# A change to a kernel

A Trainium2 kernel in raw Bass. Each change is traced through the code before it is run; then its result is given, and at the end why.

## The inputs

The reference program's inputs, by name, type and shape:

~~~text
x: float32 [32, 128, 128]
ctx_1024: float32 [32, 128, 128]
L0_attn_ddlerp_w: float32 [128, 128]
L0_attn_mix_r: float32 [128]
L0_attn_mix_k: float32 [128]
L0_attn_mix_v: float32 [128]
L0_attn_mix_g: float32 [128]
L0_attn_mix_w: float32 [128]
L0_attn_r_w: float32 [128, 128]
L0_attn_k_w: float32 [128, 128]
L0_attn_v_w: float32 [128, 128]
L0_attn_g_w: float32 [128, 128]
L0_attn_w_w: float32 [128, 128]
L0_attn_out_w: float32 [128, 128]
L0_attn_gn_weight: float32 [128]
L0_attn_gn_bias: float32 [128]
L0_xattn_wq_w: float32 [128, 1024]
L0_xattn_wq_b: float32 [1024]
L0_xattn_wk_w: float32 [128, 1024]
L0_xattn_wk_b: float32 [1024]
L0_xattn_wv_w: float32 [128, 1024]
L0_xattn_wv_b: float32 [1024]
L0_xattn_mk: float32 [1, 128, 1024]
L0_xattn_mv: float32 [1, 128, 1024]
L0_xattn_wo_w: float32 [1024, 128]
L0_xattn_wo_b: float32 [128]
L0_ffn_router_w: float32 [8, 128]
L0_ffn_w1: float32 [8, 512, 128]
L0_ffn_b1: float32 [8, 512]
L0_ffn_w2: float32 [8, 128, 512]
L0_ffn_b2: float32 [8, 128]
L1_attn_mask: int32 [2, 256]
L1_attn_Wq: float32 [128, 128]
L1_attn_Wk: float32 [128, 128]
L1_attn_Wv: float32 [128, 128]
L1_attn_gq: float32 [8]
L1_attn_bq: float32 [8]
L1_attn_gk: float32 [8]
L1_attn_bk: float32 [8]
L1_attn_Wo: float32 [128, 128]
L1_attn_bo: float32 [128]
L1_xattn_W_proj: float32 [128, 128]
L1_xattn_b_proj: float32 [128]
L1_ffn_weight: float32 [128, 128]
L1_ffn_bias: float32 [128]
L1_ffn_delta_w: float32 [128, 4]
L1_ffn_delta_act: float32 [1]
~~~

## The kernel

This version passes the check below. Parts that the changes do not touch are left out, as marked.

~~~python
from contextlib import ExitStack
import concourse.bass as bass
from concourse import mybir
F32 = mybir.dt.float32
BF16 = mybir.dt.bfloat16
U32 = mybir.dt.uint32
I32 = mybir.dt.int32
ALU = mybir.AluOpType
ACT = mybir.ActivationFunctionType
AX = mybir.AxisListType
D = 128
T = 128
SEQS = 32
GS = 4
# ... lines 15 to 17 left out
DH = D // H
DK = 64
# ... lines 20 to 26 left out
NEG = -1e30
EXP_MHALF = 0.6065306597126334
LN2 = 0.6931471805599453
ROUND = 1.5 * 2.0 ** 23
BLK = 32
NB = D // BLK
def bcast(ap, axis, n):
    shape = list(ap.shape)
    shape.insert(axis, n)
    return ap.unsqueeze(axis).to_broadcast(shape)
KEPT_SEMS = ("ld_a", "ld_b", "ld_m")
SEMS = (
    "su_set", "su_dve", "su_act", "su_pe",
    "in_x", "in_ctx", "in_ctxT", "in_ctP", "st_r", "st_v", "rep_r0", "rep_r1", "rep_v0", "rep_v1", "st_out",
    "ln_st", "ln_mv", "ln_ve", "ln_rs",
    "a_xn", "b_xn", "c_xn", "d_xn", "e_xn", "f_xn", "b_xtp", "c_xtp", "d_xtp", "e_xtp",
    "b_xt", "c_xt", "d_xt", "e_xt",
# ... lines 44 to 50 stand in the diff
    "f_xq", "f_tp", "f_t", "f_mm", "f_yb", "f_y",
)
def decoder(nc, d):
    ctx = ExitStack()
    with ctx:
        def sb(name, shape, dt=F32):
            return ctx.enter_context(nc.sbuf_tensor(name, shape, dt))
        S = {n: ctx.enter_context(nc.semaphore(n)) for n in SEMS}
        nums = [s.num for s in S.values()]
        for n in KEPT_SEMS:
            S[n] = ctx.enter_context(nc.semaphore(n))
        assert max(nums) - min(nums) == len(nums) - 1
        all_sems = range(min(nums), max(nums) + 1)
        P = ctx.enter_context(nc.psum_tensor("P", [128, 8, 512], F32))
        ident = sb("ident", [128, 128])
        identb = sb("identb", [128, 128], BF16)
        maskf = sb("maskf", [128, 2, 128])
# ... lines 68 to 70 left out
        mhalf = sb("mhalf", [128, GS])
# ... lines 72 to 83 left out
        wo = sb("wo", [128, 8, 128])
        rw = sb("rw", [128, E])
        w1 = sb("w1", [128, E * FC, 128])
        b1 = sb("b1", [128, E * FC])
        w2 = sb("w2", [128, E * FC, 128])
        b2 = sb("b2", [E, 128])
        wD = sb("wD", [128, 3 * 128])
        wDo = sb("wDo", [128, 128])
        gbqk = sb("gbqk", [128, 4])
        wE = sb("wE", [128, 128])
        bias4 = sb("bias4", [128, 4, 128])
        wf = sb("wf", [128, 128])
        wqT = sb("wqT", [128, 128])
        dlt = sb("dlt", [128, 5])
        sfac = sb("sfac", [128, 5])
        pol = sb("pol", [128, 5])
        xin = sb("xin", [128, GS, 128])
        ctk = sb("ctk", [128, GS, 128])
        ctT = sb("ctT", [128, N])
        x = sb("x", [128, GS, 128])
        xn = sb("xn", [128, GS, 128])
        xT = sb("xT", [128, N])
        st = sb("st", [128, 2, GS, 6])
        mvs = sb("mvs", [128, 2, GS, 2])
        ve = sb("ve", [128, 2, GS])
        rstd = sb("rstd", [128, 2, GS])
        big1 = sb("big1", [128, 8, N])
        big2 = sb("big2", [128, 8, N])
        big3 = sb("big3", [128, 8, N])
        QT, KT, V = big1, big2, big3
        Vt = V[:, :, :].rearrange("p a n -> p (a n)").rearrange("p (b n) -> p b n", b=GS)
        hT = big1[:, :, :].rearrange("p (e c) n -> p e c n", e=2)
        R8, KV = big2, big3
        lerp = sb("lerp", [128, 5, N])
        aw = sb("aw", [128, 8, N])
        kM = aw[:, 0:4, :].rearrange("p a n -> p (a n)").rearrange("p (b h n) -> p b h n", b=2, h=8)
        XS = sb("XS", [128, GS, T + 1])
        vm = sb("vm", [128, GS, 4, 128])
        pr = sb("pr", [128, 3, 1024])
        ptS = sb("ptS", [128, 2, 1024])
        oT = sb("oT", [128, 2, 8, 128])
        nm = sb("nm", [128, 3, 8])
        rs = sb("rs", [128, 3, 8])
        ri = sb("ri", [128, 3, 8])
        hn_m = sb("hn_m", [128, 128])
        hn_v = sb("hn_v", [128, 128])
# ... lines 130 to 146 left out
        xnA = lerp[:, 0, :].rearrange("p (b n) -> p b n", b=GS)
        xTb = lerp[:, 2, :]
        ctP = lerp[:, 4, :]
        xf = lerp[:, 3, :].rearrange("p (b n) -> p b n", b=GS)
# ... lines 151 to 153 left out
        def link(eng, ins):
            dve_steps[0] += 1
            ins.then_inc(S["dve"], 1)
            eng.wait_ge(S["dve"], dve_steps[0])
        def quantise_parts(eng, dst, src, n, factor):
            nb = n * NB
            v = [t[:, 0:n, :].rearrange("p b (k c) -> p (b k) c", c=BLK) for t in (q1, q2, q3)]
            s = src.rearrange("p b (k c) -> p (b k) c", c=BLK)
            o = dst.rearrange("p b (k c) -> p (b k) c", c=BLK)
            am, sc, rc = amax[:, 0:nb], scl[:, 0:nb], rscl[:, 0:nb]
            def scale():
                link(eng, nc.vector.tensor_reduce(am, s, AX.X, ALU.max, apply_absolute_value=True))
                link(eng, nc.vector.tensor_scalar(am, am, 1e-30, None, ALU.max))
                link(eng, nc.vector.tensor_scalar(sc.bitcast(U32), am.bitcast(U32), 0x7F800000, None,
                                                  ALU.bitwise_and))
                if n == 1:
                    link(eng, nc.vector.tensor_tensor(sc, sc, factor, ALU.mult))
# ... lines 171 to 194 stand in the diff
            k = s % 2
            for b in seqs:
                nc.vector.bn_stats(st[:, k, b, :], src[:, b, :]).then_inc(S["ln_st"], 1)
            for b in seqs:
                dve.wait_ge(S["ln_st"], GS * s + b + 1)
                nc.vector.bn_aggr(mvs[:, k, b, :], st[:, k, b, :]).then_inc(S["ln_mv"], 1)
            for b in seqs:
                dve.wait_ge(S["ln_mv"], GS * s + b + 1)
                nc.vector.tensor_scalar(ve[:, k, b:b + 1], mvs[:, k, b, 1:2], LN_EPS, None, ALU.add)\
                  .then_inc(S["ln_ve"], 1)
        def ln_pow(pool, s, seqs):
            for b in seqs:
                pool.wait_ge(S["ln_ve"], GS * s + b + 1)
                nc.gpsimd.tensor_tensor(rstd[:, s % 2, b:b + 1], ve[:, s % 2, b:b + 1], mhalf[:, b:b + 1], ALU.pow)\
                  .then_inc(S["ln_rs"], 1)
        def ln_tails(dve, s, seqs, src, dst, done):
            k = s % 2
            for b in seqs:
                dve.wait_ge(S["ln_rs"], GS * s + b + 1)
                nc.vector.tensor_scalar(dst[:, b, :], src[:, b, :], mvs[:, k, b, 0:1], rstd[:, k, b:b + 1],
                                        ALU.subtract, ALU.mult).then_inc(S[done], 1)
        ALL = range(GS)
        def layer_norm(dve, s, src, dst, done):
            ln_heads(dve, s, ALL, src)
            ln_tails(dve, s, ALL, src, dst, done)
        def inv_sqrt(dve, v, y, t):
            link(dve, nc.vector.tensor_scalar(t.bitcast(I32), v.bitcast(I32), 1, None,
                                              ALU.arith_shift_right))
            link(dve, nc.vector.tensor_scalar(y.bitcast(I32), t.bitcast(I32), -1.0, float(0x5F3759DF),
                                              ALU.mult, ALU.add))
            for _ in range(3):
                link(dve, nc.vector.scalar_tensor_tensor(out=t, in0=y, scalar=-0.5, in1=y,
                                                         op0=ALU.mult, op1=ALU.mult))
                link(dve, nc.vector.tensor_tensor(t, t, v, ALU.mult))
                link(dve, nc.vector.scalar_tensor_tensor(out=y, in0=t, scalar=1.5, in1=y,
                                                         op0=ALU.add, op1=ALU.mult))
        def head_norm(dve, dst, sq, src, g, eps):
# ... lines 232 to 235 left out
            link(dve, nc.vector.tensor_reduce(m3, src, AX.X, ALU.add))
            link(dve, nc.vector.tensor_scalar(m, m, 1.0 / DH, None, ALU.mult))
            link(dve, nc.vector.tensor_tensor(dst, src, bcast(m3, 3, DH), ALU.subtract))
            link(dve, nc.vector.tensor_tensor(sq, dst, dst, ALU.mult))
# ... lines 240 to 242 left out
            return nc.vector.tensor_tensor(dst, dst, bcast(y3, 3, DH), ALU.mult)
        def xn_transposes(pe, stage, bank):
            pe.wait_ge(S[stage + "_xn"], GS)
            for b in range(GS):
                m = nc.tensor.transpose(P[:, bank, b * T:(b + 1) * T], xn[:, b, :], ident[:, :])
            m.then_inc(S[stage + "_xtp"], 1)
        def xn_channel(act, stage, bank, dst):
            act.wait_ge(S[stage + "_xtp"], 1)
            nc.scalar.copy(dst, P[:, bank, :]).then_inc(S[stage + "_xt"], 1)
# ... lines 252 to 257 left out
        def a_tensor_norm(pe):
            pe.wait_ge(S["a_xn"], GS)
            for b in range(GS):
                m = nc.tensor.transpose(a_bank(0)[:, b * T:(b + 1) * T], xnA[:, b, :], ident[:, :])
            m.then_inc(S["a_pe"], 1)
        def a_tensor_dd(pe):
            pe.wait_ge(S["a_read"], 1)
            nc.tensor.matmul(a_bank(1), wA[:, 0, :], XS[:, :, 0:T], start=True, stop=True).then_inc(S["a_pe"], 1)
        def a_tensor_mix(pe, i):
            a_use(pe, 2 + i)
            pe.wait_ge(S["a_lerp"], i + 1)
            nc.tensor.matmul(a_bank(2 + i), wA[:, 1 + i, :], lerp[:, i, :], start=True,
                             stop=True).then_inc(S["a_pe"], 1)
        def a_tensor_g(pe):
            a_use(pe, 6)
            pe.wait_ge(S["a_lerp"], 5)
            for b in range(GS):
                m = nc.tensor.matmul(a_bank(6)[:, b * T:(b + 1) * T], lerp[:, 4, b * T:(b + 1) * T],
                                     wA[:, 5, :], start=True, stop=True)
            m.then_inc(S["a_pe"], 1)
# ... lines 278 to 299 left out
        def a_scalar_norm(act):
            a_got(act, 0)
            nc.scalar.copy(XS[:, :, 1:T + 1], b3(a_bank(0))).then_inc(S["a_read"], 1)
        def a_scalar_dd(act):
            a_got(act, 1)
            nc.scalar.activation(aw[:, 0, :], a_bank(1), ACT.Tanh).then_inc(S["a_read"], 1)
            act.wait_ge(S["a_read"], 2)
            nc.scalar.activation(aw[:, 1, :], aw[:, 0, :], ACT.Tanh, scale=0.5).then_inc(S["a_th"], 1)
        def a_scalar_r(act):
            a_got(act, 2)
            nc.scalar.copy(aw[:, 2, :], a_bank(2)).then_inc(S["a_read"], 1)
        def a_scalar_v(act):
            a_got(act, 3)
            nc.scalar.copy(aw[:, 6, :], a_bank(3)).then_inc(S["a_read"], 1)
        def a_scalar_k(act):
            a_got(act, 4)
            nc.scalar.copy(aw[:, 0, :], a_bank(4)).then_inc(S["a_read"], 1)
        def a_scalar_w(act):
            a_got(act, 5)
            nc.scalar.activation(aw[:, 1, :], a_bank(5), ACT.Tanh, scale=0.5).then_inc(S["a_read"], 1)
        def a_scalar_g(act):
            a_got(act, 6)
            nc.scalar.activation(aw[:, 4, :], a_bank(6), ACT.Tanh, scale=0.5).then_inc(S["a_g"], 1)
            nc.scalar.copy(aw[:, 5, :], a_bank(6)).then_inc(S["a_read"], 1)
        def a_scalar_o(act):
            a_got(act, 7)
            nc.scalar.copy(aw[:, 7, :], a_bank(7)).then_inc(S["a_read"], 1)
        def a_scalar_og(act):
            a_got(act, 8)
            nc.scalar.copy(aw[:, 5, :], a_bank(8)).then_inc(S["a_read"], 1)
        def a_sync(sp, beside_b):
# ... lines 331 to 334 left out
            if beside_b:
                sp.wait_ge(S["b_pv"], B_UNITS)
# ... lines 337 to 353 left out
        def a_vector_factor(dve):
            dve.wait_ge(S["a_th"], 1)
            nc.vector.tensor_scalar(aw[:, 4, :], aw[:, 1, :], -0.5, 0.5, ALU.mult, ALU.add).then_inc(S["a_fac"], 1)
# ... lines 357 to 365 left out
        def a_vector_mix(dve, lo, hi):
            dve.wait_ge(S["a_dif"], 3)
            for i in range(lo, hi):
                nc.vector.scalar_tensor_tensor(out=lerp[:, i, :], in0=aw[:, 3, :], scalar=mix[:, i:i + 1],
                                               in1=aw[:, 4, :], op0=ALU.mult, op1=ALU.add).then_inc(S["a_lerp"], 1)
        def a_vector_decay(dve):
            dve.wait_ge(S["a_read"], 6)
            link(dve, nc.vector.tensor_scalar(aw[:, 1, :], aw[:, 1, :], 0.5 * EXP_MHALF, 0.5 * EXP_MHALF,
                                              ALU.mult, ALU.add))
            nc.vector.memset(b3(aw[:, 1, :])[:, :, 0:1], 0.0).then_inc(S["a_dec"], 1)
            dve.wait_ge(S["a_dec"], 1)
# ... lines 377 to 388 left out
        def a_vector_add(dve, j):
            m = nc.vector.tensor_tensor(aw[:, 3, :], KV[:, 0, :] if j == 1 else aw[:, 3, :], KV[:, j, :], ALU.add)
            if j == DH - 1:
                m.then_inc(S["a_o"], 1)
            else:
                link(dve, m)
        def a_vector_norm(dve):
            dve.wait_ge(S["a_read"], 8)
            o4 = aw[:, 7, :].rearrange("p (b g c) -> p b g c", b=GS, c=DH)
            w4 = aw[:, 2, :].rearrange("p (b g c) -> p b g c", b=GS, c=DH)
            dve.wait_ge(S["st_r"], 16)
            link(dve, head_norm(dve, o4, w4, o4, H, GN_EPS))
            link(dve, nc.vector.tensor_tensor(b3(aw[:, 7, :]), b3(aw[:, 7, :]), bcast(gnw[:, :], 1, GS), ALU.mult))
            link(dve, nc.vector.tensor_tensor(b3(aw[:, 7, :]), b3(aw[:, 7, :]), bcast(gnb[:, :], 1, GS), ALU.add))
            nc.vector.tensor_tensor(aw[:, 4, :], aw[:, 7, :], aw[:, 5, :], ALU.mult).then_inc(S["a_og"], 1)
        def a_vector_out(dve):
            dve.wait_ge(S["a_pe"], 10)
# ... lines 406 to 422 stand in the diff
            for c in range(lo, hi):
                if c >= 6:
                    pe.wait_ge(S["b_q"], c - 1)
                elif c < 4 and beside_c:
                    pe.wait_ge(S["c_acc"], E + c)
                nc.tensor.matmul(P[:, q_bank(c), :], wq[:, c * 128:(c + 1) * 128], xTb, start=True, stop=True)\
                  .then_inc(S["b_qp"], 1)
        def b_tensor_keys(pe, lo, hi):
            for c in range(lo, hi):
                if c >= 2:
                    pe.wait_ge(S["b_k"], c - 1)
                else:
                    pe.wait_ge(S["b_q"], c + 7)
                nc.tensor.matmul(P[:, 6 + c % 2, :], wk[:, c * 128:(c + 1) * 128], ctP, start=True, stop=True)\
                  .then_inc(S["b_kp"], 1)
        VB = {0: 4, 1: 5, 2: 7, 3: 7, 4: 7, 5: 0, 6: 1, 7: 2}
        def b_tensor_values(pe, chunks, before=3):
# ... lines 440 to 446 left out
                  .then_inc(S["b_vp"], 1)
        def b_scalar_keys(act, lo, hi):
            for c in range(lo, hi):
                act.wait_ge(S["b_kp"], c + 1)
                nc.scalar.activation(KT[:, c, :], P[:, 6 + c % 2, :], ACT.Identity, bias=bqk[:, 1, c:c + 1])\
                  .then_inc(S["b_k"], 1)
        def b_scalar_queries(act, lo, hi):
            for c in range(lo, hi):
                act.wait_ge(S["b_qp"], 1 + c)
                nc.scalar.activation(QT[:, c, :], P[:, q_bank(c), :], ACT.Identity, bias=bqs[:, c:c + 1],
                                     scale=DK ** -0.5).then_inc(S["b_q"], 1)
        def b_vector_values(dve, chunks, before=3):
            for c in chunks:
                b, half = c // 2, c % 2
                dve.wait_ge(S["b_vp"], 1 + c if c < 3 else c - 2 + before)
                nc.vector.tensor_tensor(Vt[:, b, half * 512:(half + 1) * 512], P[:, VB[c], :],
                                        bv[:, half * 512:(half + 1) * 512], ALU.add).then_inc(S["b_v"], 1)
# ... lines 464 to 470 stand in the diff
                else:
# ... lines 472 to 480 stand in the diff
                    pe.wait_ge(S["b_exp"], i - 1)
                for cc in range(2):
                    for hh in range(2):
                        bank = P[:, 2 * (i % 2) + hh, :]
                        rows = slice(64 * hh, 64 * hh + 64)
                        q = QT[rows, c0 + cc, b * T:(b + 1) * T]
                        nc.tensor.matmul(bank[:, cc * KEYS:cc * KEYS + T], q, KT[rows, c0 + cc, b * T:(b + 1) * T],
                                         start=True, stop=True)
                        m = nc.tensor.matmul(bank[:, cc * KEYS + T:(cc + 1) * KEYS], q, mkT[rows, c0 + cc, :],
                                             start=True, stop=True)
                m.then_inc(S["b_s"], 1)
            def transposes(i):
                pe.wait_ge(S["b_norm"], i + 1)
                if i == 0:
                    pe.wait_ge(S["b_v"], 3)
                if i >= 1:
                    pe.wait_ge(S["b_pts"], i)
                for h in range(4):
                    for kb in range(2):
                        m = nc.tensor.transpose(P[:, 4 + kb, h * T:(h + 1) * T],
# ... lines 501 to 514 stand in the diff
                        for hh in range(2):
                            head = 2 * (c0 + cc) + hh
                            src = Vt[:, b, head * DK:(head + 1) * DK] if kb == 0 else mv[:, head * DK:(head + 1) * DK]
                            h = 2 * hh + cc
                            m = nc.tensor.matmul(out[64 * hh:64 * hh + 64, cc * T:(cc + 1) * T], src,
                                                 ptS[:, i % 2, (kb * 4 + h) * T:(kb * 4 + h + 1) * T],
# ... lines 521 to 528 stand in the diff
                m.then_inc(S["b_wo"], 1)
            for i in range(B_UNITS + LAG_PV):
                if i < B_UNITS:
                    scores(i)
                u = i - LAG_PV
                if u % 4 == 0 and u >= 4:
                    project(u // 4 - 1)
                if 0 <= i - LAG_PT < B_UNITS:
                    transposes(i - LAG_PT)
                if i >= LAG_PV:
                    values(u)
# ... lines 540 to 562 stand in the diff
                        e = nc.scalar.activation(pr[:, i % 3, h * KEYS:(h + 1) * KEYS],
                                                 P[:, 2 * (i % 2) + h // 2, (h % 2) * KEYS:(h % 2 + 1) * KEYS],
                                                 ACT.Exp, bias=nm[:, i % 3, h:h + 1],
                                                 accum_out=rs[:, i % 3, h:h + 1])
                    e.then_inc(S["b_exp"], 1)
                if i in beside:
                    beside[i]()
        def b_vector(dve, s, prev, nxt):
            def a_first():
# ... lines 572 to 585 stand in the diff
                    ln_heads(dve, s["F"], ALL, y)
            beside.update({0: lambda: b_vector_values(dve, (0,)), 1: second_beside})
            nc.vector.tensor_tensor(x[:, :, :], xin[:, :, :], bcast(bias4[:, 0, :], 1, GS), ALU.add)\
              .then_inc(S["b_x"], 1)
            dve.wait_ge(S["b_x"], 1)
            def row_max(i):
                dve.wait_ge(S["b_s"], i + 1)
                if i >= 3:
                    dve.wait_ge(S["b_exp"], i - 2)
                nc.vector.tensor_reduce(nm[:, i % 3, 0:4],
                                        P[:, 2 * (i % 2):2 * (i % 2) + 2, :].rearrange("p a (h k) -> p (a h) k", k=KEYS),
                                        AX.X, ALU.max, negate=True).then_inc(S["b_max"], 1)
            def normalise(i):
                dve.wait_ge(S["b_exp"], i + 1)
                link(dve, nc.vector.reciprocal(ri[:, i % 3, 0:4], rs[:, i % 3, 0:4]))
                for h in range(4):
# ... lines 602 to 642 stand in the diff
                    m = nc.tensor.matmul(P[:, 5, b * E:(b + 1) * E], xT[:, b * T:(b + 1) * T], rw[:, :],
                                         start=True, stop=True)
                m.then_inc(S["c_lg"], 1)
            def up(e):
                for c in range(FC):
                    n = e * FC + c
                    if n >= 4:
                        pe.wait_ge(S["c_h"], n - 3)
                    nc.tensor.matmul(P[:, n % 4, :], w1[:, n, :], xT[:, :], start=True, stop=True)\
                      .then_inc(S["c_w1"], 1)
            def down(e):
                pe.wait_ge(S["c_h"], FC * (e + 1))
                if e >= 2:
                    pe.wait_ge(S["c_acc"], e - 1)
                for b in range(GS):
                    bank = b if e == E - 1 else 4 + e % 2
                    for c in range(FC):
# ... lines 660 to 674 left out
            m.then_inc(S["c_gtp"], 1)
            down(1)
            pe.wait_ge(S["c_gt"], 1)
            for b in range(GS):
                m = nc.tensor.matmul(P[:, 6, b * T:(b + 1) * T], gT[:, b * T:(b + 1) * T], b2[:, :],
                                     start=True, stop=True)
            m.then_inc(S["c_b2"], 1)
            for e in range(3, E):
                up(e)
                if nxt and e == 6:
                    a_tensor_og(pe)
                down(e - 1)
                if nxt and e == 4:
                    a_tensor_o(pe)
                if nxt and e == 6:
                    a_tensor_out(pe)
            if nxt:
# ... lines 692 to 698 stand in the diff
                    act.wait_ge(S["c_w1"], n + 1)
                    if e >= 2:
                        act.wait_ge(S["c_w2"], e - 1)
                    nc.scalar.activation(hT[:, e % 2, c, :], P[:, n % 4, :], ACT.Gelu,
                                         bias=b1[:, n:n + 1]).then_inc(S["c_h"], 1)
            act.wait_ge(S["ld_m"], 16 * len(loads_m))
            hidden(0)
            hidden(1)
            act.wait_ge(S["c_thin"], 1)
            nc.scalar.activation(rank[:, :, :], lg[:, :, :], ACT.Tanh).then_inc(S["c_th"], 1)
            hidden(2)
            act.wait_ge(S["c_gtp"], 1)
            nc.scalar.copy(gT[:, :], P[0:E, 6, :]).then_inc(S["c_gt"], 1)
            for e in range(3, E):
                if nxt and e == 5:
                    if prev:
                        act.wait_ge(S["st_out"], 16)
# ... lines 716 to 721 left out
        def c_vector(dve, s, nxt):
# ... lines 723 to 739 left out
            dve.wait_ge(S["c_xn"], GS)
# ... lines 741 to 781 left out
            if nxt:
                a_vector_out(dve)
                dve.wait_ge(S["a_x"], 1)
                layer_norm(dve, s["B"], xin, xn, "b_xn")
            add(6)
            dve.wait_ge(S["c_acc"], E - 1)
            for b in range(GS):
# ... lines 789 to 793 left out
                ln_heads(dve, s["D"], [b], x)
            if nxt:
                dve.wait_ge(S["b_xtp"], 1)
            ln_tails(dve, s["D"], ALL, x, xn, "d_xn")
        D_UNITS = 2 * GS
        H_UNITS = 2 * D_UNITS
        h_order = [(kind, n) for n in range(2 * GS) for kind in ("pv", "wo")]
        h_ring = {key: k for k, key in enumerate(h_order)}
        h_bank = P[:, 6, 0:T]
        def h_tensor(pe, nxt):
# ... lines 804 to 834 left out
            def values(i):
                e, n, r = i // D_UNITS, i // 2, i % 2
                k0 = h_ring[("pv", n)]
# ... lines 838 to 853 left out
            def project(n):
                pe.wait_ge(S["h_ring"], h_ring[("wo", n)])
                nc.tensor.matmul(h_bank, oT[:, n % 2, 0, :], (wE if n >= GS else wDo)[:, :],
                                 start=True, stop=True).then_inc(S["h_wo"], 1)
            for i in range(H_UNITS + LAG_PV):
                if i < H_UNITS:
                    scores(i)
                u = i - LAG_PV
                if u % 2 == 0 and u >= 2:
                    project(u // 2 - 1)
                if 0 <= i - LAG_PT < H_UNITS:
                    transposes(i - LAG_PT)
                if i >= LAG_PV:
# ... lines 867 to 870 left out
                if i == LAG_PV - 1 and nxt:
# ... lines 872 to 879 left out
        def h_scalar(act):
            for i in range(H_UNITS + LAG_PT):
                if i >= LAG_PT:
                    u = i - LAG_PT
# ... lines 884 to 887 left out
                    nc.scalar.copy(ptS[:, u % 2, 0:banks.shape[1]], banks).then_inc(S["h_pts"], 1)
# ... lines 889 to 898 left out
        def h_vector(dve, s, nxt):
# ... lines 900 to 916 left out
            def read_outputs(n):
# ... lines 918 to 920 left out
                nc.vector.tensor_copy(oT[:, n % 2, 0, :], h_bank).then_inc(S["h_ring"], 1)
            def read_projected(n):
# ... lines 923 to 926 left out
                if n < GS:
                    dve.wait_ge(S["h_ring"], h_ring[("wo", n)] + 1)
                    ln_heads(dve, s["E"], [b], x)
            def normalised(b):
                ln_tails(dve, s["E"], [b], x, xn, "e_xn")
                dve.wait_ge(S["e_xn"], b + 1)
                link(dve, nc.vector.tensor_tensor(x[:, b, :], x[:, b, :], bias4[:, 2, :], ALU.add))
            for i in range(H_UNITS + LAG_PV):
# ... lines 935 to 938 left out
                if LAG_PT <= i < H_UNITS + LAG_PT and i % 2 == 0:
                    copy_transposes(i - LAG_PT)
# ... lines 941 to 944 left out
                if i >= LAG_PV and i % 2 == 0:
# ... lines 946 to 1005 left out
        def d_scalar(act, prev, nxt):
# ... lines 1007 to 1011 left out
            if prev:
# ... lines 1013 to 1019 left out
            nc.scalar.activation(kTd, P[:, 5, :], ACT.Identity, bias=gbqk[:, 3:4], scale=gbqk[:, 2:3])\
              .then_inc(S["d_k"], 1)
            act.wait_ge(S["d_qkp"], 2)
            nc.scalar.activation(qT, P[:, 4, :], ACT.Identity, bias=gbqk[:, 1:2], scale=gbqk[:, 0:1])\
# ... lines 1024 to 1044 left out
        def e_tensor(pe, i, nxt):
            if 6 <= i < 6 + 2 * GS and i % 2 == 0:
# ... lines 1047 to 1052 left out
                nc.tensor.transpose(P[:, 7, b * T:(b + 1) * T], xn[:, b, :], ident[:, :]).then_inc(S["e_xtp"], 1)
        def e_scalar(act, b):
            act.wait_ge(S["e_xtp"], b + 1)
            nc.scalar.activation(xT[:, b * T:(b + 1) * T], P[:, 7, b * T:(b + 1) * T], ACT.Copy,
                                 scale=DH ** -0.5).then_inc(S["e_xt"], 1)
        def f_tensor_transposes(pe):
            pe.wait_ge(S["f_xq"], 1)
            for b in range(GS):
                m = nc.tensor.transpose(P[:, 7, b * T:(b + 1) * T], xf[:, b, :], ident[:, :])
            m.then_inc(S["f_tp"], 1)
        def f_tensor_product(pe):
            pe.wait_ge(S["f_t"], 1)
            for b in range(GS):
                m = nc.tensor.matmul(P[:, 7, b * T:(b + 1) * T], xfT[:, b * T:(b + 1) * T], wqT[:, :],
                                     start=True, stop=True)
            m.then_inc(S["f_mm"], 1)
        def f_scalar(act):
            act.wait_ge(S["f_tp"], 1)
            nc.scalar.copy(xfT, P[:, 7, :]).then_inc(S["f_t"], 1)
        def f_vector_norm(dve, s):
            ln_tails(dve, s["F"], ALL, y, xf, "f_xn")
            dve.wait_ge(S["f_xn"], GS)
# ... lines 1075 to 1077 left out
        def f_vector_out(dve):
            dve.wait_ge(S["f_mm"], 1)
            dve.wait_ge(S["f_yb"], 1)
            nc.vector.tensor_tensor(y, y, P[:, 7, :].rearrange("p (b n) -> p b n", b=GS), ALU.add)\
              .then_inc(S["f_y"], 1)
# ... lines 1083 to 1092 left out
        loads_b = [
            (wk, d["wk"]), (wq, d["wq"]), (wv, d["wv"]), (bv, bcast(d["bv"], 0, 128)),
            (mkT, d["mkT"].rearrange("(c p) m -> p c m", p=128)),
            (mv, d["mv"]), (wo, d["wo"].rearrange("(c p) n -> p c n", p=128)),
# ... lines 1097 to 1103 left out
        def load(eng, loads, sem):
            with nc.allow_non_contiguous_dma(reason="weights, once"):
                for dst, src in loads:
                    eng.dma_start(dst[tuple(slice(None) for _ in dst.shape)], src).then_inc(S[sem], 16)
        with nc.Block() as block:
            @block.sync
            def _(sp):
                sp.dma_start(xin[:, :, :], d["x"][0:GS].rearrange("b t c -> t b c")).then_inc(S["in_x"], 16)
# ... lines 1112 to 1120 left out
            def _(pool):
                ln_pow(pool, 0, ALL)
                a_gpsimd_diff(pool)
                a_gpsimd(pool)
                ln_pow(pool, 1, ALL)
            @block.tensor
            def _(pe):
                pe.wait_ge(S["ld_a"], 16 * len(loads_a))
                a_tensor_norm(pe)
                a_tensor_dd(pe)
                for i in range(4):
                    a_tensor_mix(pe, i)
                a_tensor_g(pe)
                pe.wait_ge(S["su_dve"], 1)
                nc.tensor.transpose(P[:, 5, 0:128], xf[:, 0, :], ident[:, :]).then_inc(S["su_pe"], 1)
# ... lines 1136 to 1146 left out
            def _(act):
                act.wait_ge(S["ld_a"], 16 * len(loads_a))
                nc.scalar.mul(bqs[:, :], bqk[:, 0, :], DK ** -0.5)
                nc.scalar.activation(pol[:, :], dlt[:, :], ACT.Tanh, scale=4.0).then_inc(S["su_act"], 1)
                a_scalar_norm(act)
                a_scalar_dd(act)
                a_scalar_r(act)
                a_scalar_v(act)
                a_scalar_k(act)
                a_scalar_w(act)
                a_scalar_g(act)
                act.wait_ge(S["su_pe"], 1)
                nc.scalar.copy(wqT[:, :], P[:, 5, 0:128])
# ... lines 1160 to 1166 left out
            def _(dve):
                nc.vector.memset(XS[:, :, :], 0.0).then_inc(S["su_set"], 1)
                nc.vector.memset(mhalf[:, :], -0.5).then_inc(S["su_set"], 1)
# ... lines 1170 to 1172 left out
                layer_norm(dve, 0, xin, xnA, "a_xn")
                dve.wait_ge(S["ld_a"], 16 * len(loads_a))
                a_vector_factor(dve)
                a_vector_mix(dve, 0, 5)
                a_vector_decay(dve)
# ... lines 1178 to 1186 left out
                link(dve, nc.vector.memset(sfac[:, :], 1.0))
                for k in range(9, 0, -1):
                    link(dve, nc.vector.scalar_tensor_tensor(out=sfac[:, :], in0=sfac[:, :], scalar=1.0 / k,
                                                             in1=dlt[:, :], op0=ALU.mult, op1=ALU.mult))
                    link(dve, nc.vector.tensor_scalar(sfac[:, :], sfac[:, :], 1.0, None, ALU.add))
                link(dve, nc.vector.tensor_scalar(sfac[:, :], sfac[:, :], 0.25, None, ALU.mult))
                quantise(dve, xf[:, 0:1, :], wf[:, :].unsqueeze(1), 1, sfac[:, 0:4]).then_inc(S["su_dve"], 1)
# ... lines 1194 to 1201 left out
                layer_norm(dve, 1, xin, xn, "b_xn")
# ... lines 1203 to 1205 left out
        def group(g, prev, nxt):
            dve_steps[0] = 0
            s = {n: k for k, n in enumerate(("F" if prev else "") + ("ACBDE" if nxt else "CDE"))}
            with nc.Block() as block:
                @block.sync
                def _(sp):
# ... lines 1212 to 1215 left out
                    if nxt:
                        following = bass.ds(g * GS + GS, GS)
                        sp.wait_ge(S["b_x"], 1)
                        sp.dma_start(xin[:, :, :], d["x"][following].rearrange("b t c -> t b c"))\
                          .then_inc(S["in_x"], 16)
                    if prev:
# ... lines 1222 to 1227 left out
                    if prev:
                        sp.wait_ge(S["st_out"], 16)
                @block.gpsimd
                def _(pool):
                    if prev:
                        ln_pow(pool, s["F"], ALL)
                        f_gpsimd_bias(pool)
                    if nxt:
                        ln_pow(pool, s["A"], ALL)
                        ln_pow(pool, s["C"], [0])
                        a_gpsimd_diff(pool)
                        ln_pow(pool, s["C"], [1, 2, 3])
                    else:
                        ln_pow(pool, s["C"], ALL)
                    if nxt:
                        a_gpsimd(pool)
                        ln_pow(pool, s["B"], ALL)
                    ln_pow(pool, s["D"], ALL)
                    h_gpsimd(pool, s)
                @block.tensor
                def _(pe):
                    b_tensor(pe, prev, nxt)
# ... lines 1250 to 1253 left out
                def _(act):
                    b_scalar(act, prev, nxt)
                    c_scalar(act, prev, nxt)
                    d_scalar(act, prev, nxt)
                    h_scalar(act)
                @block.vector
                def _(dve):
                    b_vector(dve, s, prev, nxt)
# ... lines 1262 to 1270 left out
        with nc.Block() as block:
# ... lines 1272 to 1276 left out
            def _(pool):
                ln_pow(pool, 0, ALL)
                f_gpsimd_bias(pool)
            @block.tensor
            def _(pe):
                f_tensor_transposes(pe)
                f_tensor_product(pe)
            @block.scalar
            def _(act):
                f_scalar(act)
            @block.vector
            def _(dve):
                ln_heads(dve, 0, ALL, y)
                f_vector_norm(dve, {"F": 0})
                quantise(dve, xf, xf, GS, sfac[:, 4:5]).then_inc(S["f_xq"], 1)
                f_vector_out(dve)
def kernel(**inputs):
# ... lines 1294 to 1304 left out
    arrays = {
# ... lines 1306 to 1314 left out
        "mkT": tr(i["L0_xattn_mk"][0]), "mv": i["L0_xattn_mv"][0], "wo": i["L0_xattn_wo_w"],
# ... lines 1316 to 1326 left out
    for name, a in arrays.items():
        a = _np.ascontiguousarray(a)
        feeds["in_" + name] = a
        d[name] = nc.dram_tensor("in_" + name, a.shape, _mybir.dt.from_np(a.dtype), kind="ExternalInput").ap()
    d["out"] = nc.dram_tensor("out", i["x"].shape, F32, kind="ExternalOutput").ap()
    for name in ("scr_r", "scr_v"):
        d[name] = nc.dram_tensor(name, (128, N), F32, kind="Internal").ap()
# ... lines 1334 to 1336 left out
~~~

## The check

Each version is built for the chip and then run in the instruction-level simulator with its race detector on. The run must end, and the outputs must be finite and agree with the reference within bounds. A version can fail by a data race, a semaphore race, a deadlock, NaN or inf, wrong values, a read of memory that it has not written, or a refusal by the build. The simulator fills memory that was never written with NaN and refuses most reads of bytes that still belong to an earlier tile. The race detector takes semaphore waits and drains, with what follows from them, as order. Queue order serves between TensorE's matmuls and transposes, except in the row-tile case below; on another engine it does not order a compute instruction's write after an earlier compute instruction's read, whatever the distance. It also counts as data races, when nothing orders them, two engines on one PSUM bank and 32-partition quadrant, reads included; two matmuls from different row tiles of one tiling mode into one bank and quadrant; and two Pool instructions in which different Q7 cores both read or both write the same 16 partitions, the cores being counted from each operand's start partition. A wait on an engine's compute instruction covers its earlier compute instructions. Most reads of SBUF or PSUM bytes last written under another tensor's name are refused, padding included.

## Change 1, to the kernel above

~~~diff
--- before.py
+++ after.py
@@ -44,7 +44,7 @@
     "dve",
     "a_pe", "a_read", "a_th", "a_fac", "a_dif", "a_g", "a_lerp", "a_dec", "a_kv", "a_scan", "a_o", "a_og", "a_x",
     "b_qp", "b_kp", "b_vp", "b_k", "b_v", "b_q", "b_x",
-    "b_s", "b_max", "b_exp", "b_norm", "b_pt", "b_pts", "b_pv", "b_ring", "b_wo",
+    "b_s", "b_max", "b_exp", "b_norm", "b_pt", "b_pts", "b_pv", "b_ot", "b_wo", "b_add",
     "c_lg", "c_th", "c_thin", "c_gate", "c_gtp", "c_gt", "c_b2", "c_w1", "c_h", "c_w2", "c_acc",
     "d_qkv", "d_sq", "d_qkn", "d_qkp", "d_q", "d_k", "d_vm", "e_vm",
     "h_km0", "h_km", "h_s", "h_max", "h_exp", "h_norm", "h_pt", "h_pts", "h_ptv", "h_pv", "h_ring", "h_wo",
@@ -171,24 +171,26 @@
                 else:
                     link(eng, nc.vector.tensor_scalar(sc, sc, factor, None, ALU.mult))
                 link(eng, nc.vector.reciprocal(rc, sc))
+            def scaled():
                 link(eng, nc.vector.tensor_tensor(v[0], s, bcast(rc, 2, BLK), ALU.mult))
-            def spacing():
                 link(eng, nc.vector.tensor_scalar(v[0], v[0], 6.0, -6.0, ALU.min, ALU.max))
                 link(eng, nc.vector.tensor_scalar(v[1].bitcast(U32), v[0].bitcast(U32), 0x7FFFFFFF, None,
                                                   ALU.bitwise_and))
+            def spacing():
                 link(eng, nc.vector.tensor_scalar(v[1], v[1], 1.0, 4.0, ALU.max, ALU.min))
                 link(eng, nc.vector.tensor_scalar(v[1].bitcast(U32), v[1].bitcast(U32), 0x7F800000, None,
                                                   ALU.bitwise_and))
-            def rounding():
                 link(eng, nc.vector.scalar_tensor_tensor(out=v[2], in0=v[1], scalar=0.5 * ROUND, in1=v[0],
                                                          op0=ALU.mult, op1=ALU.add))
+            def rounding():
                 link(eng, nc.vector.scalar_tensor_tensor(out=v[0], in0=v[1], scalar=-0.5 * ROUND, in1=v[2],
                                                          op0=ALU.mult, op1=ALU.add))
                 return nc.vector.tensor_tensor(o, v[0], bcast(sc, 2, BLK), ALU.mult)
-            return scale, spacing, rounding
+            return scale, scaled, spacing, rounding
         def quantise(eng, dst, src, n, factor):
-            scale, spacing, rounding = quantise_parts(eng, dst, src, n, factor)
+            scale, scaled, spacing, rounding = quantise_parts(eng, dst, src, n, factor)
             scale()
+            scaled()
             spacing()
             return rounding()
         def ln_heads(dve, s, seqs, src):
@@ -406,17 +408,6 @@
             nc.vector.tensor_tensor(xin[:, :, :], xin[:, :, :], b3(a_bank(9)), ALU.add).then_inc(S["a_x"], 1)
         B_UNITS = 4 * GS
         LAG_PT, LAG_PV = 2, 3
-        def b_ring_order():
-            order = []
-            for i in range(B_UNITS + LAG_PV):
-                if i >= LAG_PV:
-                    u = i - LAG_PV
-                    if u % 4 == 0 and u >= 4:
-                        order.append(("wo", u // 4 - 1))
-                    order.append(("pv", u))
-            order.append(("wo", GS - 1))
-            return {key: n for n, key in enumerate(order)}, order
-        b_ring, b_order = b_ring_order()
         def q_bank(c):
             return c if c < 4 else 6 + c % 2
         def b_tensor_queries(pe, lo, hi, beside_c):
@@ -464,7 +455,7 @@
         def b_tensor(pe, prev, nxt):
             beside = {0: lambda: b_tensor_values(pe, (0,)), 1: lambda: b_tensor_values(pe, (1, 2))}
             if prev:
-                beside.update({6: lambda: f_tensor_transposes(pe), 7: lambda: f_tensor_product(pe)})
+                beside.update({7: lambda: f_tensor_transposes(pe), 8: lambda: f_tensor_product(pe)})
             def a_start():
                 if prev:
                     pe.wait_ge(S["f_y"], 1)
@@ -472,9 +463,8 @@
                     pe.wait_ge(S["b_v"], 3)
                 a_tensor_norm(pe)
             if nxt:
-                beside.update({9: a_start, 10: lambda: a_tensor_dd(pe), 13: lambda: a_tensor_mix(pe, 0),
-                               14: lambda: a_tensor_mix(pe, 1), 15: lambda: a_tensor_mix(pe, 2),
-                               16: lambda: a_tensor_mix(pe, 3), 17: lambda: a_tensor_g(pe)})
+                beside.update({10: a_start, 11: lambda: a_tensor_dd(pe), 13: lambda: a_tensor_mix(pe, 0),
+                               14: lambda: a_tensor_mix(pe, 1), 15: lambda: a_tensor_mix(pe, 2)})
             def scores(i):
                 b, c0 = i // 4, 2 * (i % 4)
                 if i >= 2:
@@ -501,14 +491,13 @@
                                                 pr[:, i % 3, h * KEYS + kb * T:h * KEYS + (kb + 1) * T],
                                                 ident[:, :])
                 m.then_inc(S["b_pt"], 1)
-            def ring(key):
-                n = b_ring[key]
-                if n >= 1:
-                    pe.wait_ge(S["b_ring"], n)
-                return P[:, 6, 0:256]
+            out = P[:, 6, 0:256]
             def values(i):
                 b, c0 = i // 4, 2 * (i % 4)
-                out = ring(("pv", i))
+                if i >= 1:
+                    pe.wait_ge(S["b_ot"], i)
+                if i >= 4 and i % 4 == 0:
+                    pe.wait_ge(S["b_add"], i // 4)
                 pe.wait_ge(S["b_pts"], i + 1)
                 for cc in range(2):
                     for kb in range(2):
@@ -521,8 +510,7 @@
                                                  start=(kb == 0), stop=(kb == 1))
                 m.then_inc(S["b_pv"], 1)
             def project(b):
-                out = ring(("wo", b))
-                pe.wait_ge(S["b_ring"], b_ring[("pv", 4 * b + 3)] + 1)
+                pe.wait_ge(S["b_ot"], 4 * b + 4)
                 for c in range(8):
                     m = nc.tensor.matmul(out[:, 0:128], oT[:, b % 2, c, :], wo[:, c, :],
                                          start=(c == 0), stop=(c == 7))
@@ -540,23 +528,33 @@
                 if i in beside:
                     beside[i]()
             project(GS - 1)
+            if nxt:
+                a_tensor_mix(pe, 3)
+                a_tensor_g(pe)
         def b_scalar(act, prev, nxt):
             beside = {}
             if prev:
-                beside.update({6: lambda: f_scalar(act)})
-            if nxt:
-                beside.update({9: lambda: a_scalar_norm(act), 10: lambda: a_scalar_dd(act),
+                beside.update({7: lambda: f_scalar(act)})
+            if nxt:
+                beside.update({10: lambda: a_scalar_norm(act), 11: lambda: a_scalar_dd(act),
                                13: lambda: a_scalar_r(act), 14: lambda: a_scalar_v(act),
-                               15: lambda: a_scalar_k(act), 16: lambda: a_scalar_w(act),
-                               17: lambda: a_scalar_g(act)})
-            for i in range(B_UNITS + LAG_PT):
-                if i >= LAG_PT:
+                               15: lambda: a_scalar_k(act)})
+            for i in range(B_UNITS + LAG_PV):
+                if LAG_PT <= i < B_UNITS + LAG_PT:
                     u = i - LAG_PT
                     act.wait_ge(S["b_pt"], u + 1)
                     if u >= 2:
                         act.wait_ge(S["b_pv"], u - 1)
                     nc.scalar.copy(ptS[:, u % 2, :], P[:, 4:6, :].rearrange("p a n -> p (a n)"))\
                       .then_inc(S["b_pts"], 1)
+                if i >= LAG_PV:
+                    u = i - LAG_PV
+                    b, c0 = u // 4, 2 * (u % 4)
+                    act.wait_ge(S["b_pv"], u + 1)
+                    if b >= 2:
+                        act.wait_ge(S["b_wo"], b - 1)
+                    nc.scalar.copy(oT[:, b % 2, c0:c0 + 2, :],
+                                   P[:, 6, 0:256].rearrange("p (c q) -> p c q", c=2)).then_inc(S["b_ot"], 1)
                 if i < B_UNITS:
                     act.wait_ge(S["b_max"], i + 1)
                     for h in range(4):
@@ -572,14 +570,14 @@
                 dve.wait_ge(S["in_x"], 16)
                 ln_heads(dve, s["A"], ALL, xin)
             beside = {}
-            scale, spacing, rounding = quantise_parts(dve, xf, xf, GS, sfac[:, 4:5])
+            scale, scaled, spacing, rounding = quantise_parts(dve, xf, xf, GS, sfac[:, 4:5])
             if prev:
-                beside.update({2: lambda: f_vector_norm(dve, s), 3: scale, 4: spacing,
-                               5: lambda: rounding().then_inc(S["f_xq"], 1), 8: lambda: f_vector_out(dve)})
-            if nxt:
-                beside.update({6: a_first, 7: lambda: ln_tails(dve, s["A"], ALL, xin, xnA, "a_xn"),
-                               10: lambda: a_vector_factor(dve), 12: lambda: a_vector_mix(dve, 0, 2), 13: lambda: a_vector_mix(dve, 2, 4),
-                               14: lambda: a_vector_mix(dve, 4, 5), 18: lambda: a_vector_decay(dve)})
+                beside.update({2: lambda: f_vector_norm(dve, s), 3: scale, 4: scaled, 5: spacing,
+                               6: lambda: rounding().then_inc(S["f_xq"], 1), 9: lambda: f_vector_out(dve)})
+            if nxt:
+                beside.update({7: a_first, 8: lambda: ln_tails(dve, s["A"], ALL, xin, xnA, "a_xn"),
+                               11: lambda: a_vector_factor(dve), 12: lambda: a_vector_mix(dve, 0, 2),
+                               13: lambda: a_vector_mix(dve, 2, 4), 14: lambda: a_vector_mix(dve, 4, 5)})
             def second_beside():
                 b_vector_values(dve, (1, 2))
                 if prev:
@@ -602,41 +600,26 @@
                     t = pr[:, i % 3, h * KEYS:(h + 1) * KEYS]
                     m = nc.vector.tensor_scalar(t, t, ri[:, i % 3, h:h + 1], None, ALU.mult)
                 m.then_inc(S["b_norm"], 1)
-            def read_ring(key):
-                n = b_ring[key]
-                src = P[:, 6, 0:256]
-                kind, k = key
-                if kind == "pv":
-                    dve.wait_ge(S["b_pv"], k + 1)
-                    b, c0 = k // 4, 2 * (k % 4)
-                    if b >= 2:
-                        dve.wait_ge(S["b_wo"], b - 1)
-                    nc.vector.tensor_copy(oT[:, b % 2, c0:c0 + 2, :],
-                                          src.rearrange("p (c q) -> p c q", c=2)).then_inc(S["b_ring"], 1)
-                else:
-                    dve.wait_ge(S["b_wo"], k + 1)
-                    nc.vector.tensor_tensor(x[:, k, :], x[:, k, :], src[:, 0:128], ALU.add)\
-                      .then_inc(S["b_ring"], 1)
-                    dve.wait_ge(S["b_ring"], n + 1)
-                    ln_heads(dve, s["C"], [k], x)
-                    c_pending.append(k)
-            todo, c_pending = list(b_order), []
+            def add_projected(b):
+                dve.wait_ge(S["b_wo"], b + 1)
+                nc.vector.tensor_tensor(x[:, b, :], x[:, b, :], P[:, 6, 0:128], ALU.add).then_inc(S["b_add"], 1)
+                dve.wait_ge(S["b_add"], b + 1)
+                ln_heads(dve, s["C"], [b], x)
             for i in range(B_UNITS + LAG_PV):
                 if i < B_UNITS:
                     row_max(i)
                 if 1 <= i <= B_UNITS:
                     normalise(i - 1)
-                if c_pending:
-                    ln_tails(dve, s["C"], [c_pending.pop()], x, xn, "c_xn")
-                if i >= LAG_PV:
-                    if todo[0][0] == "wo":
-                        read_ring(todo.pop(0))
-                    read_ring(todo.pop(0))
+                if i >= 8 and i % 4 == 0:
+                    ln_tails(dve, s["C"], [i // 4 - 2], x, xn, "c_xn")
+                if i >= 7 and i % 4 == 3:
+                    add_projected(i // 4 - 1)
                 if i in beside:
                     beside[i]()
-            read_ring(todo.pop(0))
-            assert not todo
-            ln_tails(dve, s["C"], [c_pending.pop()], x, xn, "c_xn")
+            add_projected(GS - 1)
+            ln_tails(dve, s["C"], [GS - 1], x, xn, "c_xn")
+            if nxt:
+                a_vector_decay(dve)
         def c_tensor(pe, nxt):
             def router():
                 for b in range(GS):
@@ -692,7 +675,11 @@
                 xn_transposes(pe, "b", 7)
             down(E - 1)
         def c_scalar(act, prev, nxt):
+            if nxt:
+                a_scalar_w(act)
             xn_channel(act, "c", 4, xT[:, :])
+            if nxt:
+                a_scalar_g(act)
             def hidden(e):
                 for c in range(FC):
                     n = e * FC + c
~~~

### Trace

1. The hunks, in order.
   - Semaphores: `b_ring` goes, `b_ot` and `b_add` come.
   - `quantise_parts`: three parts become four, same instructions.
   - `b_ring_order` is removed.
   - `b_tensor` beside table: F transposes and product 6/7 to 7/8, `a_start` 9 to 10, `dd` 10 to 11, mix 3 and g leave the table.
   - `values`/`project`: ring waits become `b_ot` and `b_add` waits on bank 6.
   - After `project(GS - 1)`: `a_tensor_mix(pe, 3)`, `a_tensor_g(pe)`.
   - `b_scalar`: beside moves, loop to 19 trips, ScalarE copies bank 6 into `oT`.
   - `b_vector`: beside moves (`a_first` 6 to 7, tails 7 to 8, factor 10 to 11), decay leaves the table.
   - `read_ring` becomes `add_projected`; C tails at i = 8, 12, 16 and the end.
   - `c_scalar`: `a_scalar_w` and `a_scalar_g` around `xn_channel`.

2. `quantise_parts`. The order of links is unchanged: scale, `v[0]` multiply, clamp, mask, clamp, mask, add, then the last two. `quantise` calls all four parts. With `prev` they run at i = 3, 4, 5, 6, after `f_vector_norm` at 2. Each link waits for its own count, so operations interleaved between the parts do not disturb it. This closes.

3. Bank 6 between TensorE and ScalarE. Does `values(i)` overwrite what ScalarE still reads? It waits `b_ot >= i`; the copy of unit i-1 makes `b_ot` = i. `values(1)` waits 1, `values(8)` waits 8, `values(15)` waits 15. The copy waits `b_pv >= u + 1`. Every direction has a wait. A PSUM read into SBUF is legal for ScalarE.

4. Bank 6 between `project` and `add_projected`. `project(0)` waits `b_ot >= 4`, then `b_wo` = 1; VectorE reads `P[:, 6, 0:128]` after `b_wo >= 1` and makes `b_add` 1; `values(4)` waits `b_add >= 1`. At `values(12)` the wait is 3, supplied by `add_projected(2)`. `project(3)` waits 16, the last copy, u = 15 at i = 18, inside the 19 trips. ScalarE and VectorE never meet on the bank: the copy of unit 4 follows `b_pv >= 5`, which follows `b_add >= 1`.

5. `oT` slots. Units 8 to 11 write slot 0 again; `b >= 2` waits `b_wo >= 1`, after `project(0)` read it. Units 12 to 15 wait `b_wo >= 2`. `project(b)` waits `b_ot >= 4b + 4`, so it sees all eight chunks. This closes.

6. Can the loops block through bank 6 at i = 7? TensorE issues `scores(7)` (needs `b_exp >= 6`), `project(0)` (needs `b_ot >= 4`, ScalarE's trip 6), `transposes(5)` (needs `b_norm >= 6`, VectorE's trip 6), `values(4)` (needs `b_add >= 1`). VectorE's trip 7 runs `row_max(7)`, `normalise(6)` (needs `b_exp >= 7`, ScalarE's trip 6), then `add_projected(0)`, which needs `b_wo >= 1`. The bank handshake has no cycle, and the `tensor_tensor` that makes `b_add` 1 can run.

7. What follows it inside `add_projected(0)` is `ln_heads(dve, s["C"], [0], x)`. The LN semaphores are counted by pass: `nc.vector.bn_stats(...)` adds one to `ln_st`, and the next loop has `dve.wait_ge(S["ln_st"], GS * s + b + 1)`. Are all earlier passes issued by then? The indices come from `("F" if prev else "") + ("ACBDE" if nxt else "CDE")`: A comes before C. With `nxt` and no `prev`, A = 0 and C = 1; with both, F = 0, A = 1, C = 2.

8. Where are A's heads issued? Only `a_first` holds `ln_heads(dve, s["A"], ALL, xin)`, and the table now has `7: a_first`. In one VectorE trip the printed order is `row_max`, `normalise`, C tails, `add_projected`, and last `if i in beside: beside[i]()`. The condition `i >= 7 and i % 4 == 3` is first true at i = 7. So `add_projected(0)`, with C's head for b = 0, stands ahead of `a_first` in the same trip. In the kernel before the change `a_first` stood at i = 6, ahead of the `("wo", 0)` read at i = 7.

9. Values for the first group, with no `prev` and with `nxt`. The semaphores start the group at zero, as `dve_steps[0] = 0` and pass indices from 0 imply; the clearing lines are left out. Before i = 7 no head has run. C's `bn_stats` for b = 0 makes `ln_st` 1. The wait is `GS * 1 + 0 + 1` = 5. The remaining increments are the four of `a_first`, behind this wait on the same in-order queue. No other engine increments `ln_st`. For a middle group F's four heads ran at i = 1, so `ln_st` reaches 5 and the wait asks 9: the same stop. Only the final group, without `nxt`, has C directly after F and would get through.

10. Does anything release VectorE? No: the wait is VectorE's own, on VectorE's own later work. The rest then drains and stops: `scores(8)` needs `b_exp >= 7` and passes; `row_max(8)` is never issued, so `b_max` stays at 8 and ScalarE waits for 9 in its trip 8. GpSimd waits for `ln_ve` of pass A. The block never ends.

11. The remaining places, briefly. `a_tensor_mix(3)` needs `a_lerp >= 4` from i = 13, and g needs `a_lerp >= 5` from i = 14. ScalarE runs w before `xn_channel`, and g after it; TensorE issues g before the C transposes. C's last tails come before `a_vector_decay`, which waits `a_read >= 6` from `a_scalar_w`. That tail order has no cycle. The bank map behind `a_bank` and `a_use` is left out. VectorE's factor at i = 11 waits `a_th` from ScalarE's trip 11, whose copy of unit 8 needs `b_add >= 2`; `add_projected(1)` comes ahead of the factor, so that closes too.

12. Weighing. The bank 6 handshake is ordered both ways, and no unordered access shows before i = 7 of the first group. The LN count in step 9 fails on every schedule: VectorE is expected to wait for `ln_st >= 5` at 1, with the missing increments queued behind it. The forecast is a hang.

Verdict before the run: it deadlocks (chance of passing: 3 in 100).

### Result

The version deadlocked.

~~~text
DeadlockException: Deadlock detected!
simulate(): machine quiescent with 31 timeline(s) still parked — deadlock:
  core 0 I-2082: parked on SemWait { wait: SyncWait { sync_type: semaphore, id: 155, ant_name: Some("b_max"), wait_mode: sem_ge_imm, wait_value: Some(9), wait_reg: None }, receive_overhead_ns: 8 }
  core 0 I-2617: parked on SemWait { wait: SyncWait { sync_type: semaphore, id: 115, ant_name: Some("ln_st"), wait_mode: sem_ge_imm, wait_value: Some(5), wait_reg: None }, receive_overhead_ns: 7 }
[cut]
~~~

## Trying a fix

Steps 8 and 9 found it: `I-2617` is VectorE's wait for `ln_st` 5, before `a_first`; `I-2082`, waiting for `b_max` 9, is step 10's consequence. A's heads must precede C's; key 6 holds `rounding`, and moving every beside call ahead would block factor at 11.

~~~diff
--- before.py
+++ after.py
@@ -576,5 +576,5 @@
                                6: lambda: rounding().then_inc(S["f_xq"], 1), 9: lambda: f_vector_out(dve)})
             if nxt:
-                beside.update({7: a_first, 8: lambda: ln_tails(dve, s["A"], ALL, xin, xnA, "a_xn"),
+                beside.update({8: lambda: ln_tails(dve, s["A"], ALL, xin, xnA, "a_xn"),
                                11: lambda: a_vector_factor(dve), 12: lambda: a_vector_mix(dve, 0, 2),
                                13: lambda: a_vector_mix(dve, 2, 4), 14: lambda: a_vector_mix(dve, 4, 5)})
@@ -613,4 +613,6 @@
                 if i >= 8 and i % 4 == 0:
                     ln_tails(dve, s["C"], [i // 4 - 2], x, xn, "c_xn")
+                if nxt and i == 7:
+                    a_first()
                 if i >= 7 and i % 4 == 3:
                     add_projected(i // 4 - 1)
~~~

In trip 7 A's four heads now bring `ln_st` to 4, or to 8 after F, before C's first wait for 5 or 9. GpSimd's order, A then `[0]` of C, matches. `a_first` waits only for `in_x`, whose DMA likely needs nothing later than `b_x`. The later bank 6 counts close. A second fault could still hide in the moved A steps, behind the left-out `a_bank` and `a_use`; that risk is moderate. Chance of passing: 85 in 100.

The patched version passed the check.

The run confirms that issuing A's heads ahead of `add_projected(0)` ends the deadlock, and no second fault shows; the patched version was not run on a chip. It cures the fault, and the other moves stay. The add that releases bank 6 to `values(4)` now stands behind A's heads. Trip 6, after `rounding`, would also keep the pass order. The forecast's word on the `in_x` DMA guesses at left-out lines.

## Why change 1 failed

The deciding rule, a cumulative count per pass, comes from the code: heads must be issued in the order of the pass numbers, within one trip as well. A chip would hang too: the Trainium skill's page on debugging hangs names unsatisfiable semaphore waits as a cause, and no other engine increments `ln_st` in the printed lines.

The trace in hindsight. The forecast of a hang was right. Step 8 decided it, by the order within trip 7, and step 9 did the sum. Step 10's account of the stalled `b_max` holds as well. The result bears out step 9's assumption that the group's count starts at zero: the two `layer_norm` passes of the first block add eight to `ln_st`, so an uncleared count would have passed the wait for 5. The value 5 also rules out a middle group, where the wait would have asked 9; the stop in a middle group is not run. The bank 6 handshake of steps 3 to 6 kept its lines in the patched version, which passed, and that settles the doubt in the simulator. Step 11 left the `a_bank` and `a_use` map open, since those lines are left out; the same run shows no fault there.

To carry over. When a change moves scheduled work among loop trips and a shared semaphore counts passes cumulatively, list the passes in issue order on the incrementing engine, including order within one trip, and compare it with the pass numbering.
